# A change to a kernel

A Trainium2 kernel in raw Bass. Each change is traced through the code before it is run; then its result is given, and at the end why.

## The inputs

From the reference program:

~~~python
kernel_name = 'mk_adj_resnorm_d2_adj_r2_696db3'
~~~

The reference program's inputs, by name, type and shape:

~~~text
x: float32 [128, 128, 256]
adj: float32 [128, 128]
L0_gnn_weight: float32 [256, 256]
L0_gnn_bias: float32 [256]
L1_gnn_w3_w: float32 [256, 512]
L1_gnn_w3_b: float32 [256]
L1_gnn_u3_w: float32 [256, 256]
L1_gnn_u3_b: float32 [256]
L1_gnn_w4_w: float32 [256, 512]
L1_gnn_w4_b: float32 [256]
L1_gnn_w5_w: float32 [256, 512]
L1_gnn_w5_b: float32 [256]
L1_gnn_u5_w: float32 [256, 256]
L1_gnn_u5_b: float32 [256]
~~~

## The kernel

This version passes the check below. Parts that the changes do not touch are left out, as marked.

~~~python
from contextlib import ExitStack
import concourse.bass as bass
from concourse import mybir
F32 = mybir.dt.float32
F32R = mybir.dt.float32r
ALU = mybir.AluOpType
ACT = mybir.ActivationFunctionType
P = 128
G = 4
C = 2
Q = 32
BLOCKS = P // Q
STEPS = 3
EPS = 1e-5
def gnn_kernel(nc, x, adj_t, w0, b0, w3_t, w4_t, w5_t, u3_t, u5_t, biases, out):
    B, N, D = x.shape
    assert N == P and D == C * P and B % G == 0
    GROUPS = B // G
    COLS = G * N
    WIDE = C * COLS
    RUN = G * Q
    MOVED = 16 * BLOCKS
    X_RING = 4
    H_RING = 8
    NAT_RING = 8
    FOUR = 4
    ROUND = FOUR * STEPS
    SLOTS = GROUPS * STEPS
    LAST = GROUPS - 1
# ... lines 30 to 63 left out
    LAST_RESULT, LAST_STORE = 2, 3
    LATE = GROUPS - FOUR
    END = output_slot(LAST) + LAST_STORE
# ... lines 67 to 73 left out
    out_groups = out.rearrange("(n b) m d -> n m b d", b=G)
    with ExitStack() as ctx:
        def sb(name, shape, dt=F32):
            return ctx.enter_context(nc.sbuf_tensor(name, shape, dt))
        def sem(name):
            return ctx.enter_context(nc.semaphore(name))
# ... lines 80 to 88 left out
        ident = sb("ident", [P, P])
        minus_half, minus_one, eps = sb("minus_half", [P, G]), sb("minus_one", [P, G]), sb("eps", [P, G])
# ... lines 91 to 99 left out
        h_t = some(H_RING, sb, "h_t", [P, BLOCKS, C, RUN])
        h_hi, h_lo = sb("h_hi", [P, C, COLS], F32R), sb("h_lo", [P, C, COLS], F32R)
        h_blocks = some(2, sb, "h_blocks", [P, BLOCKS, C * RUN])
        h_landed = some(2, sb, "h_landed", [P, BLOCKS, C, RUN])
        nat_hi, nat_lo = sb("nat_hi", [P, C, COLS], F32R), sb("nat_lo", [P, C, COLS], F32R)
        a_blocks, a_landed = sb("a_blocks", [P, BLOCKS, C, RUN]), sb("a_landed", [P, BLOCKS, C, RUN])
        a_hi, a_lo = some(2, sb, "a_hi", [P, C, COLS], F32R), some(2, sb, "a_lo", [P, C, COLS], F32R)
        rh = sb("rh", [P, C, COLS])
        rh_hi, rh_lo = sb("rh_hi", [P, C, COLS], F32R), sb("rh_lo", [P, C, COLS], F32R)
        z_sb, hv = sb("z_sb", [P, C, COLS]), sb("hv", [P, C, COLS])
        result = some(2, sb, "result", [P, G, D])
        def as_weights(buffer):
            return buffer[:, :, :].rearrange("p b (k o) -> p (b k) o", o=D)
        w_raw = {"w3": as_weights(result[0]), "w4": as_weights(result[1]), "w5": as_weights(h_blocks[0])}
        u_raw = {"u3": as_weights(h_blocks[1])[:, 0:C, :], "u5": as_weights(h_blocks[1])[:, C:2 * C, :]}
        gate_raw = {**{n: w[:, 0:C, :] for n, w in w_raw.items()}, **u_raw}
        def norm_buffers(name):
            return (sb(name + "_sums", [P, G, 6]), sb(name + "_meanvar", [P, G, 2]),
                    sb(name + "_var_eps_sb", [P, G]), sb(name + "_rstd_sb", [P, G]),
                    sb(name + "_mean_rstd", [P, G]), sb(name + "_shift", [P, G]))
# ... lines 120 to 126 stand in the diff
        h_scratch, a_scratch = some(2, scratch, "h_scratch"), some(2, scratch, "a_scratch")
        def bank_pair(name):
            return ctx.enter_context(nc.psum_tensor(name, [P, C, COLS], F32))
        ps_r, ps_h, ps_a, ps_l = bank_pair("ps_r"), bank_pair("ps_h"), bank_pair("ps_a"), bank_pair("ps_l")
        first_state = {g: h_t[(g + 2) % H_RING] for g in (LAST - 1, LAST)}
        last_sum = a_blocks[:, :, :, :].rearrange("p j c x -> p (j c x)").rearrange("p (c x) -> p c x", c=C)
        last_result = x_in[LAST % X_RING]
        def batches_first(c):
            return last_sum[:, c, :].rearrange("p (b j e) -> p j b e", j=BLOCKS, e=Q)
        def quadrants_first(tensor, c):
            return tensor[:, c, :].rearrange("p (j b e) -> p j b e", j=BLOCKS, e=Q)
        def by_node(ps):
            return ps[:, :, :].rearrange("p c (b d) -> p (c b) d", d=D)
# ... lines 140 to 143 left out
        def by_batch_and_chunk(tensor):
            return tensor[:, :, :].rearrange("p c (r n) -> p (c r) n", n=N)
        def in_batches(h0):
            return h0[:, :, :, :].rearrange("p i c x -> p (i c x)").rearrange("p (b d) -> p b d", d=D)
        def first_banks(g):
            return (ps_a, ps_l, ps_h, ps_l)[g] if g < FOUR else ps_l
        def first_parts(g):
            return (nat_hi, nat_lo) if g in (1, 3) else (ax_hi, ax_lo)
        def batch_bank(b):
            return (ps_h, ps_r)[b // C][:, b % C, 0:C * N].rearrange("p (c n) -> p c n", c=C)
        def half_bank(half):
            return ps_l[:, half, :].rearrange("p (c x) -> p c x", c=C)
        def chunks_first(tensor):
            return tensor[:, :, :, :].rearrange("p j c x -> p c j x")
        def in_quadrants(tensor):
# ... lines 159 to 164 stand in the diff
        bias_spread, bias_ready, ones_ready = sem("bias_spread"), sem("bias_ready"), sem("ones_ready")
        gate_in = {n: sem(n + "_in") for n in NAMES}
        x_half = sem("x_half")
        x_summed, x_centred, x_spread_ready = sem("x_summed"), sem("x_centred"), sem("x_spread_ready")
        x_eps_added, x_rstd_ready, x_scaled = sem("x_eps_added"), sem("x_rstd_ready"), sem("x_scaled")
        out_summed, out_centred, out_spread_ready = sem("out_summed"), sem("out_centred"), sem("out_spread_ready")
        out_eps_added, out_rstd_ready, out_scaled = sem("out_eps_added"), sem("out_rstd_ready"), sem("out_scaled")
# ... lines 172 to 175 left out
        x_loaded, out_stored = some(X_RING, sem, "x_loaded"), some(2, sem, "out_stored")
        h0_written, h0_moved = sem("h0_written"), sem("h0_moved")
        h0_again = {g: sem(f"h0_again_{g}") for g in (LAST - 1, LAST)}
        last_stored = sem("last_stored")
# ... lines 180 to 186 left out
        biases_ready, norm_constants = sem("biases_ready"), sem("norm_constants")
# ... lines 188 to 191 left out
        r_ready, z_ready, hv_ready = sem("r_ready"), sem("z_ready"), sem("hv_ready")
        h0_ready, out_ready = sem("h0_ready"), sem("out_ready")
        ax_lo_ready, nat_lo_ready, h_lo_ready = sem("ax_lo_ready"), sem("nat_lo_ready"), sem("h_lo_ready")
        a_lo_ready, rh_ready, rh_lo_ready = sem("a_lo_ready"), sem("rh_ready"), sem("rh_lo_ready")
        diff_ready, scaled_ready, h_ready = sem("diff_ready"), sem("scaled_ready"), sem("h_ready")
        a_blocks_ready, h_blocks_ready = sem("a_blocks_ready"), sem("h_blocks_ready")
        h0_blocks_ready = sem("h0_blocks_ready")
        y_added, h0_stats, h0_var, rows_ready = sem("y_added"), sem("h0_stats"), sem("h0_var"), sem("rows_ready")
        last_ops, last_ready, last_t_done, last_stats = (sem("last_ops"), sem("last_ready"), sem("last_t_done"),
# ... lines 201 to 209 stand in the diff
        out_var_eps, out_rstd, out_mean, out_shift = (sem("out_var_eps"), sem("out_rstd"), sem("out_mean"),
                                                      sem("out_shift"))
        block = ctx.enter_context(nc.Block())
        @block.sync
        def _(sp):
            def weights(w):
                return w.rearrange("(c p) o -> p c o", p=P)
            def load_gate(name, w):
                sp.dma_start(w_raw[name] if name in w_raw else u_raw[name], weights(w)).then_inc(gate_in[name], 16)
            def load(g):
                if g >= X_RING:
                    sp.wait_ge(h0_ready, g - X_RING + 1)
                sp.dma_start(x_in[g % X_RING][:, :, :], x_groups[g]).then_inc(x_loaded[g % X_RING], 16)
            def to_dram(dst, blocks, written):
                sp.dma_start(dst, blocks).then_inc(written, 16)
            def to_quadrants(landed, src, moved):
                by_target = src.rearrange("(i q) j e -> j q i e", q=Q)
# ... lines 227 to 229 left out
            def write_a(s):
                n = s - FOUR
                half = n % 2
                sp.wait_ge(a_blocks_ready, n + 1)
                if n >= 2:
                    sp.wait_ge(a_moved[half], (n // 2) * MOVED)
                to_dram(a_scratch[half], a_blocks[:, :, :, :].rearrange("p j c x -> p j (c x)"), a_written[half])
            def read_a(s):
                n = s - FOUR
                half = n % 2
                sp.wait_ge(a_written[half], (n // 2 + 1) * 16)
                sp.wait_ge(a_lo_ready, s)
                to_quadrants(a_landed[:, :, :, :], a_scratch[half], a_moved[half])
            def write_h(m):
                half = m % 2
                sp.wait_ge(h_blocks_ready, m + 1)
                if m >= 2:
                    sp.wait_ge(h_moved[half], (m // 2) * MOVED)
                to_dram(h_scratch[half], h_blocks[half][:, :, :], h_written[half])
            def read_h(m):
                half = m % 2
                sp.wait_ge(h_written[half], (m // 2 + 1) * 16)
                if m >= 2:
                    g, t = MOVES[m - 2]
                    if t < STEPS - 1:
                        sp.wait_ge(nat_lo_ready, slot_of(g, t + 1) - FOUR + 1)
                    else:
                        sp.wait_ge(res_added, g + 1)
                to_quadrants(h_landed[half][:, :, :, :], h_scratch[half], h_moved[half])
            def write_h0(g):
                sp.wait_ge(h0_blocks_ready, g + 1)
                if g >= 1:
                    sp.wait_ge(h0_moved, g * MOVED)
                if g - 1 in h0_again:
                    sp.wait_ge(h0_again[g - 1], MOVED)
                to_dram(h0_scratch, h0_blocks[:, :, :], h0_written)
            def read_h0(g):
                sp.wait_ge(h0_written, (g + 1) * 16)
                if g >= H_RING:
                    sp.wait_ge(h_blocks_ready, nth_move[g - H_RING, STEPS - 1] + 1)
                to_quadrants(h_t[g % H_RING][:, :, :, :], h0_scratch, h0_moved)
            def read_h0_again(g):
                sp.wait_ge(h_blocks_ready, nth_move[g + 2 - H_RING, STEPS - 1] + 1)
                to_quadrants(first_state[g][:, :, :, :], h0_scratch, h0_again[g])
            def write_x(g):
                n = g - FOUR
                sp.wait_ge(x_blocks_ready, n + 1)
                if n >= 1:
                    sp.wait_ge(x_moved, n * MOVED)
                to_dram(x_scratch, flat_blocks(a_blocks).rearrange("p (i x) -> p i x", i=BLOCKS)
                        if turned_in_a_blocks(g) else h0_blocks[:, :, :], x_written)
            def read_x(g):
                sp.wait_ge(x_written, (g - FOUR + 1) * 16)
                if g >= H_RING:
                    sp.wait_ge(h_blocks_ready, nth_move[g - H_RING, STEPS - 1] + 1)
                to_quadrants(h_t[g % H_RING][:, :, :, :], x_scratch, x_moved)
# ... lines 286 to 295 stand in the diff
            sp.dma_start(x_in[0][:, G // 2:G, :], x_groups[0][:, G // 2:G, :]).then_inc(x_loaded[0], 16)
            load(1)
            load(2)
            load_gate("w4", w4_t)
# ... lines 300 to 304 left out
            sp.dma_start(bias_in[:, :, :], biases).then_inc(gate_bias_in, 16)
# ... lines 306 to 309 left out
            for s in range(END + 1):
                h0_next = group_at(s, BLOCKS_AT, 1) if s + 1 >= FOUR else s + 1
                x_next = group_at(s, TURN, 1)
                if FOUR <= s + 1 < SLOTS:
# ... lines 314 to 320 left out
                if FOUR <= s + 1 < SLOTS:
                    read_a(s + 1)
                if h0_next is not None:
                    read_h0(h0_next)
                if x_next is not None:
                    read_x(x_next)
# ... lines 327 to 333 stand in the diff
                    write_h(nth_move[at(s - 1)])
                    read_h(nth_move[at(s - 1)])
# ... lines 336 to 342 stand in the diff
        def _(pe):
            def split_product(psum, name, hi, lo, start, stop, signal=None, wait=None, outputs=range(C)):
                w_hi, w_lo = gate_hi[name], gate_lo[name]
                for o in outputs:
# ... lines 347 to 414 left out
            def graph_by_features(g):
# ... lines 416 to 420 left out
                rows = in_batches(h0_nat[FOUR + g])
# ... lines 422 to 468 left out
            def candidate_product(s):
# ... lines 470 to 473 left out
                else:
                    pe.wait_ge(hv_ready, 2 * s)
                split_product(ps_h, "w5", a_hi[half], a_lo[half], True, False)
            def gates(s):
# ... lines 478 to 483 left out
                def rh_parts(k, c):
                    if k == 0:
                        pe.wait_ge(rh_hi_ready, 2 * s + c + 1)
                    if k == 2:
                        pe.wait_ge(rh_lo_ready, 2 * s + c + 1)
# ... lines 489 to 501 left out
            pe.matmul(ps_l[:, 0, 0:D], ones[:, :], bias_one[:, :], start=True, stop=True).then_inc(bias_spread, 1)
# ... lines 503 to 521 left out
            for s in range(1, SLOTS):
                if s + 1 < SLOTS:
# ... lines 524 to 528 left out
                r_product(s)
                candidate_product(s)
                gates(s)
            pe.wait_ge(ident_ready, 1)
# ... lines 533 to 541 stand in the diff
                return act.activation(dst, src, ACT.Copy)
            def first_batch_high(b):
                act.wait_ge(ax_done, b + 1)
                copy(ax_hi[:, :, b * N:(b + 1) * N], batch_bank(b)).then_inc(ax_hi_ready, 1)
            def first_graph_high(g):
                hi, _ = first_parts(g)
# ... lines 548 to 552 left out
            def bias_rows():
                act.wait_ge(bias_spread, 1)
                copy(bias_row[:, :], ps_l[:, 0, 0:D]).then_inc(bias_ready, 1)
            def turned_high(g):
                act.wait_ge(y_done, after(g - 1))
                act.wait_ge(x_moved, (g - FOUR + 1) * MOVED)
                copy(by_batch_and_chunk(ax_hi).rearrange("p r (j e) -> p j r e", e=Q),
                     h_t[g % H_RING][:, :, :, :].rearrange("p j c (b e) -> p j (c b) e", e=Q)).then_inc(xt_hi_ready, 1)
# ... lines 561 to 568 stand in the diff
                total.then_inc(ready, 1)
            def spreads(rows, squares, neg_mean, into, ready):
                for b in range(G):
                    spread = act.activation(squares(b), rows(b), ACT.Square, bias=neg_mean[:, b:b + 1],
                                            scale=1.0 / 16, accum_out=into[:, b:b + 1])
# ... lines 574 to 584 left out
            def result_totals(g):
                if g < LATE:
# ... lines 587 to 591 left out
            def result_spreads(g):
                act.wait_ge(out_centred, min(g, LATE) + 1)
                if g >= 2:
                    act.wait_ge(out_stored[g % 2], (g // 2) * 16)
                spreads(lambda b: rows_of(result_rows(g), b), lambda b: result_batch(g, b), out_pass[1], out_pass[2], out_spread_ready)
            def first_norm(g):
# ... lines 598 to 601 left out
                _, _, _, rstd, _, shift = h0_norm
                for b in range(G):
                    if g < FOUR:
                        nm = act.activation(in_batches(h0_nat[FOUR + g])[:, b, :], x_in[g % X_RING][:, b, :],
                                            ACT.Identity, bias=shift[:, b:b + 1], scale=rstd[:, b:b + 1])
                    else:
                        nm = act.activation(rows_of(h0_nat[g % NAT_RING], b),
                                            x_in[g % X_RING][:, b, :].rearrange("p (c i f) -> p c i f", c=C, f=Q),
                                            ACT.Identity, bias=shift[:, b:b + 1], scale=rstd[:, b:b + 1])
                nm.then_inc(h0_ready, 1)
            ROWS = (2, 4, 6, 7)
            def first_rows(g):
                act.wait_ge(h0_ready, g + 1)
                for b in range(G):
                    cp = copy(rows_of(h0_nat[g], b), in_batches(h0_nat[FOUR + g])[:, b, :].rearrange(
# ... lines 617 to 643 stand in the diff
                    act.wait_ge(a_done, s)
                else:
                    act.wait_ge(y_done, after(FOUR - 1))
                if t == 0:
# ... lines 648 to 654 left out
            def state_high(s):
# ... lines 656 to 664 left out
                copy(in_quadrants(h_hi), chunks_first(h_t[g % H_RING])).then_inc(h_hi_ready, 1)
            def graph_high(s):
# ... lines 667 to 669 left out
                if n < 0:
                    act.wait_ge(a_done, s + 1)
                    copy(a_hi[half][:, :, :], ps_a[:, :, :]).then_inc(a_hi_ready, 1)
                else:
                    act.wait_ge(a_moved[n % 2], (n // 2 + 1) * MOVED)
                    copy(in_quadrants(a_hi[half]), chunks_first(a_landed)).then_inc(a_hi_ready, 1)
            def gate_high(name):
                copy(gate_hi[name][:, :, :], gate_raw[name]).then_inc(gates_hi_ready, 1)
            def reset_gate(s):
                for c in range(C):
                    act.wait_ge(r_done, 2 * s + c + 1)
                    act.activation(rh[:, c, :], ps_r[:, c, :], ACT.Sigmoid, bias=bias_r[:, c:c + 1]).then_inc(r_ready, 1)
            def reset_high(s):
                for c in range(C):
                    act.wait_ge(rh_ready, 2 * s + c + 1)
                    copy(rh_hi[:, c, :], rh[:, c, :]).then_inc(rh_hi_ready, 1)
            def update_gate(s):
                if s >= 1:
                    act.wait_ge(h_ready, s)
                for c in range(C):
                    act.wait_ge(z_done, 2 * s + c + 1)
                    act.activation(z_sb[:, c, :], ps_r[:, c, :], ACT.Sigmoid, bias=bias_z[:, c:c + 1]).then_inc(z_ready, 1)
            def candidate(s, c):
                act.wait_ge(h_done, 2 * s + c + 1)
                act.activation(hv[:, c, :], ps_h[:, c, :], ACT.Tanh, bias=bias_h[:, c:c + 1]).then_inc(hv_ready, 1)
# ... lines 695 to 724 left out
            for s in range(END + 1):
# ... lines 726 to 746 left out
                if s + 1 < SLOTS:
# ... lines 748 to 755 left out
                if s < SLOTS - 1:
                    update_gate(s)
                if (g := group_at(s, MEASURE)) is not None:
                    first_spreads(g)
                for g in early_output_at(s, MEAN):
# ... lines 761 to 771 stand in the diff
                    candidate(s, 0)
                if s == PRODUCT[FOUR] - 1:
                    turned_high(FOUR)
        @block.vector
        def _(dve):
            def low_part(dst, full, hi):
                return dve.tensor_tensor(dst, full, hi.bitcast(F32), ALU.subtract)
            def statistics(norm, rows, measured, aggregated, g, consumed, batches=range(G)):
                sums, meanvar = norm[0], norm[1]
                for b in batches:
                    st = dve.bn_stats(sums[:, b, :], rows(b))
                st.then_inc(measured, 1)
                if g >= 1:
                    dve.wait_ge(consumed, g)
                dve.wait_ge(measured, g + 1)
                for b in range(G):
                    mv = dve.bn_aggr(meanvar[:, b, :], sums[:, b, :])
                mv.then_inc(aggregated, 1)
# ... lines 790 to 793 left out
            def first_half_sum():
                rows, half = x_in[0], G // 2
                dve.wait_ge(y_done, 1)
                dve.wait_ge(half_biased, 1)
                dve.tensor_tensor(rows[:, 0:half, :], by_node(ps_a)[:, 0:half, :], rows[:, 0:half, :],
                                  ALU.add).then_inc(y_added, 1)
# ... lines 800 to 804 left out
                dve.tensor_tensor(rows[:, half:G, :], by_node(ps_a)[:, half:G, :], rows[:, half:G, :],
                                  ALU.add).then_inc(y_added, 1)
# ... lines 807 to 834 left out
            def first_sum(g):
                rows = x_in[g % X_RING]
# ... lines 837 to 842 left out
            def first_blocks(g):
# ... lines 844 to 849 left out
                if g < FOUR:
                    rows = in_batches(h0_nat[FOUR + g])
                    by_batch = h0_blocks[:, :, :].rearrange("p i (c b f) -> p b c i f", c=C, f=Q)
                    for b in range(G):
                        tr = dve.transpose(by_batch[:, b], rows[:, b, :].rearrange("p (c i f) -> p c i f", c=C, f=Q))
                else:
                    tr = dve.transpose(h0_blocks[:, :, :].rearrange("p i (x f) -> p (i x) f", f=Q),
                                       h0_nat[g % NAT_RING][:, :, :, :].rearrange("p i c (b f) -> p (i c b) f", f=Q))
                tr.then_inc(h0_blocks_ready, 1)
            def residual(g):
# ... lines 860 to 865 left out
                rows = result_rows(g)
# ... lines 867 to 871 left out
                sums, meanvar = out_norm[0], out_norm[1]
                for b in range(G):
                    st = dve.bn_stats(sums[:, b, :], rows_of(rows, b))
# ... lines 875 to 877 left out
                for b in range(G):
                    mv = dve.bn_aggr(meanvar[:, b, :], sums[:, b, :])
                mv.then_inc(out_var, 1)
            def graph_blocks(s):
# ... lines 882 to 887 left out
                tr = dve.transpose(flat_blocks(a_blocks).rearrange("p (x e) -> p x e", e=Q),
# ... lines 889 to 895 left out
            def state_low(s):
                dve.wait_ge(h_hi_ready, s + 1)
                low_part(in_quadrants(h_lo), chunks_first(h_t[at(s)[0] % H_RING]),
                         in_quadrants(h_hi)).then_inc(h_lo_ready, 1)
            def graph_low(s):
                half = s % 2
                dve.wait_ge(a_hi_ready, s + 1)
                if s < FOUR:
                    low_part(a_lo[half][:, :, :], ps_a[:, :, :], a_hi[half][:, :, :]).then_inc(a_lo_ready, 1)
                else:
                    low_part(in_quadrants(a_lo[half]), chunks_first(a_landed),
                             in_quadrants(a_hi[half])).then_inc(a_lo_ready, 1)
            def reset(s):
                g, t = at(s)
                for c in range(C):
                    dve.wait_ge(r_ready, 2 * s + c + 1)
                    dve.tensor_tensor(in_quadrants(rh)[:, c], in_quadrants(rh)[:, c], h_t[g % H_RING][:, :, c, :],
                                      ALU.mult).then_inc(rh_ready, 1)
                for c in range(C):
                    dve.wait_ge(rh_hi_ready, 2 * s + c + 1)
                    low_part(rh_lo[:, c, :], rh[:, c, :], rh_hi[:, c, :]).then_inc(rh_lo_ready, 1)
            def update(s):
                state = chunks_first(h_t[at(s)[0] % H_RING])
                dve.wait_ge(hv_ready, 2 * s + 2)
                dve.tensor_tensor(in_quadrants(hv), in_quadrants(hv), state, ALU.subtract).then_inc(diff_ready, 1)
                dve.wait_ge(z_ready, 2 * s + 2)
                dve.wait_ge(diff_ready, s + 1)
                dve.tensor_tensor(hv[:, :, :], hv[:, :, :], z_sb[:, :, :], ALU.mult).then_inc(scaled_ready, 1)
                dve.wait_ge(scaled_ready, s + 1)
                if at(s) == (LAST - 1, STEPS - 1):
                    dve.wait_ge(with_first, 1)
                    dve.tensor_tensor(state, in_quadrants(hv), chunks_first(first_state[LAST - 1]),
                                      ALU.add).then_inc(h_ready, 1)
                else:
                    dve.tensor_tensor(state, in_quadrants(hv), state, ALU.add).then_inc(h_ready, 1)
            def state_blocks(g, t):
# ... lines 932 to 936 left out
                dve.transpose(h_blocks[half][:, :, :].rearrange("p j (x f) -> p (j x) f", f=Q),
                              h_t[g % H_RING][:, :, :, :].rearrange("p j c (b e) -> p (j c b) e", e=Q)
                              ).then_inc(h_blocks_ready, 1)
            def last_prepare():
                s = SLOTS - 1
                state = chunks_first(h_t[LAST % H_RING])
                dve.wait_ge(z_ready, 2 * s + 2)
                dve.tensor_tensor(in_quadrants(rh)[:, 1], in_quadrants(z_sb)[:, 1], state[:, 1],
                                  ALU.mult).then_inc(last_ops, 1)
                dve.wait_ge(last_ops, 1)
                dve.wait_ge(with_first, 2)
                dve.tensor_tensor(in_quadrants(rh)[:, 1], chunks_first(first_state[LAST])[:, 1], in_quadrants(rh)[:, 1],
# ... lines 949 to 993 stand in the diff
            dve.wait_ge(w0_hi_ready, 1)
            low_part(w0_lo[:, :, :], w0_raw[:, :, :], w0_hi[:, :, :]).then_inc(w0_ready, 1)
            for b in range(G):
# ... lines 997 to 1015 left out
            dve.tensor_tensor(bias_h[:, :], bias_in[:, 2, :], bias_in[:, 4, :], ALU.add).then_inc(biases_ready, 1)
            for s in range(END + 1):
# ... lines 1018 to 1052 left out
                    turned_low(g)
                for g in output_at(s, SUM_UP):
                    residual(g)
                if s == SLOTS - 1:
# ... lines 1057 to 1062 stand in the diff
            pool.memset(minus_half[:, :], -0.5)
            pool.memset(minus_one[:, :], -1.0)
            pool.memset(to_neg_mean[:, :], -1.0 / (16 * D))
            pool.memset(sixteen[:, :], 16.0)
            pool.memset(ones[:, :], 1.0).then_inc(ones_ready, 1)
            pool.memset(eps[:, :], EPS).then_inc(norm_constants, 1)
            pool.wait_ge(norm_constants, 1)
            def add_bias(g):
                if g == 0:
                    pool.wait_ge(bias_ready, 1)
                    for half, done in ((slice(0, G // 2), half_biased), (slice(G // 2, G), x_biased)):
                        pool.wait_ge(ax_done, half.stop)
                        pool.tensor_tensor(x_in[0][:, half, :], x_in[0][:, half, :],
                                           bias_row[:, :].unsqueeze(1).to_broadcast([P, G // 2, D]),
                                           ALU.add).then_inc(done, 1)
                    return
                pool.wait_ge(ax_done, summed(g))
                pool.tensor_tensor(x_in[g % X_RING][:, :, :], x_in[g % X_RING][:, :, :],
                                   bias_row[:, :].unsqueeze(1).to_broadcast([P, G, D]), ALU.add).then_inc(x_biased, 1)
            def add_bias_in_halves(g, s):
                rows = x_in[g % X_RING]
                pool.wait_ge(x_blocks_ready, g - FOUR + 1)
                for half, (produced, done) in enumerate(((a_done, s + 2), (h_ready, s))):
                    pool.wait_ge(produced, done)
                    b = slice(half * G // 2, (half + 1) * G // 2)
                    add = pool.tensor_tensor(rows[:, b, :], rows[:, b, :],
                                             bias_row[:, :].unsqueeze(1).to_broadcast([P, G // 2, D]), ALU.add)
                    add.then_inc(half_biased if half == 0 else x_biased, 1)
            def centre(buffers, n, summed, centred):
                total, neg_mean, _ = buffers
                pool.wait_ge(summed, n + 1)
                pool.tensor_tensor(neg_mean[:, :], total[:, :], to_neg_mean[:, :], ALU.mult).then_inc(centred, 1)
            def scale_of_passes(norm, buffers, n, spread_ready, eps_added, rstd_ready, scaled, shift_ready):
                _, _, var_eps, rstd, mean_rstd, shift = norm
                _, neg_mean, spread = buffers
                pool.wait_ge(spread_ready, n + 1)
                pool.tensor_tensor(var_eps[:, :], spread[:, :], eps[:, :], ALU.add).then_inc(eps_added, 1)
                pool.wait_ge(eps_added, n + 1)
                pool.tensor_tensor(rstd[:, :], var_eps[:, :], minus_half[:, :], ALU.pow).then_inc(rstd_ready, 1)
                pool.wait_ge(rstd_ready, n + 1)
                pool.tensor_tensor(mean_rstd[:, :], neg_mean[:, :], rstd[:, :], ALU.mult).then_inc(scaled, 1)
                pool.wait_ge(scaled, n + 1)
                pool.tensor_tensor(shift[:, :], mean_rstd[:, :], sixteen[:, :], ALU.mult).then_inc(shift_ready, 1)
            def scale_and_shift(norm, g, var_ready, eps_added, rstd_ready, mean_ready, shift_ready, used, earlier):
                _, meanvar, var_eps, rstd, mean_rstd, shift = norm
                pool.wait_ge(var_ready, g + 1)
                if earlier >= 1:
                    pool.wait_ge(used, earlier)
                pool.tensor_tensor(var_eps[:, :], meanvar[:, :, 1], eps[:, :], ALU.add).then_inc(eps_added, 1)
                pool.wait_ge(eps_added, g + 1)
                pool.tensor_tensor(rstd[:, :], var_eps[:, :], minus_half[:, :], ALU.pow).then_inc(rstd_ready, 1)
                pool.wait_ge(rstd_ready, g + 1)
# ... lines 1115 to 1120 stand in the diff
                pool.wait_ge(h_ready, slot_of(g, STEPS - 2) + 1)
                pool.wait_ge(h0_again[g], MOVED)
                pool.tensor_tensor(first_state[g][:, :, :, :], first_state[g][:, :, :, :], h_t[g % H_RING][:, :, :, :],
                                   ALU.add).then_inc(with_first, 1)
            def add_halves(name):
                pool.wait_ge(gate_in[name], 16)
                w = w_raw[name]
                pool.tensor_tensor(w[:, 0:C, :], w[:, 0:C, :], w[:, C:2 * C, :], ALU.add).then_inc(gate_sum[name], 1)
# ... lines 1129 to 1139 left out
            pool.tensor_tensor(gate_raw["w3"], gate_raw["w3"], gate_raw["w4"], ALU.subtract).then_inc(gate_sum["w3"], 1)
# ... lines 1141 to 1143 left out
            pool.affine_select(out=ident[:, :], in_=ident[:, :], compare_op=ALU.not_equal, fill=1.0, base=0,
                               pattern=[[-1, P]], channel_multiplier=1).then_inc(ident_ready, 1)
            for s in range(END + 1):
                for g in first_state:
# ... lines 1148 to 1151 left out
                if (g := group_at(s, MEASURE)) is not None:
                    centre(x_pass, g - FOUR, x_summed, x_centred)
                    scale_of_passes(h0_norm, x_pass, g - FOUR, x_spread_ready, x_eps_added, x_rstd_ready, x_scaled,
                                    h0_shift)
                for g in early_output_at(s, SPREAD):
                    scale_of_passes(out_norm, out_pass, g, out_spread_ready, out_eps_added, out_rstd_ready, out_scaled,
# ... lines 1158 to 1172 stand in the diff
    import concourse.bacc as bacc
    from concourse.bass_utils import run_bass_kernel_spmd
    def t(a):
        return np.ascontiguousarray(np.asarray(a).T)
# ... lines 1177 to 1195 left out
~~~

## The check

Each version is built for the chip and then run in the instruction-level simulator with its race detector on. The run must end, and the outputs must be finite and agree with the reference within bounds. A version can fail by a data race, a semaphore race, a deadlock, NaN or inf, wrong values, a read of memory that it has not written, or a refusal by the build. The simulator fills memory that was never written with NaN and refuses most reads of bytes that still belong to an earlier tile.

## Change 1, to the kernel above

~~~diff
--- before.py
+++ after.py
@@ -120,7 +120,9 @@
         h0_norm, out_norm = norm_buffers("h0"), norm_buffers("out")
         def pass_buffers(name):
             return sb(name + "_total", [P, G]), sb(name + "_neg_mean", [P, G]), sb(name + "_spread", [P, G])
-        late_norm = (None, None) + tuple(sb(f"late_{n}", [P, G]) for n in ("var_eps", "rstd", "mean_rstd", "shift"))
+        late_var_eps, late_rstd_sb, late_neg_mean, last_neg_mean = (
+            sb(n, [P, G]) for n in ("late_var_eps_sb", "late_rstd_sb", "late_neg_mean", "last_neg_mean"))
+        last_sums = sb("last_sums", [P, G, C, 6])
         x_pass, out_pass = pass_buffers("x"), pass_buffers("out")
         to_neg_mean, sixteen = sb("to_neg_mean", [P, G]), sb("sixteen", [P, G])
         h0_scratch, x_scratch = scratch("h0_scratch"), scratch("x_scratch")
@@ -159,6 +161,12 @@
             return tensor[:, :, :].rearrange("p c (j x) -> p c j x", j=BLOCKS)
         def result_rows(g):
             return h0_nat[g % NAT_RING] if g < LAST - 1 else h_landed[nth_move[g, STEPS - 1] % 2]
+        def result_batch(g, b):
+            return result[g % 2][:, b, :].rearrange("p (c i f) -> p c i f", c=C, f=Q)
+        def last_rows(b):
+            return ps_l[:, :, b * P:(b + 1) * P]
+        def last_result_batch(b):
+            return last_result[:, b, :].rearrange("p (c f) -> p c f", c=C)
         def rows_of(tensor, b):
             return tensor[:, :, :, b * Q:(b + 1) * Q].rearrange("p i c f -> p c i f")
         adj_in, w0_in, bias_in_s, gate_bias_in = sem("adj_in"), sem("w0_in"), sem("bias_in_s"), sem("gate_bias_in")
@@ -201,9 +209,12 @@
                                                          sem("last_stats"))
         with_first, last_var = sem("with_first"), sem("last_var")
         last_half, last_out = sem("last_half"), sem("last_out")
-        late_shift, late_half = sem("late_shift"), sem("late_half")
-        last_var_eps, last_rstd, last_mean, last_shift = (sem("last_var_eps"), sem("last_rstd"), sem("last_mean"),
-                                                          sem("last_shift"))
+        last_var_eps, last_rstd, last_centred, last_shifted = (sem("last_var_eps"), sem("last_rstd"),
+                                                               sem("last_centred"), sem("last_shifted"))
+        late_eps_added, late_rstd, late_centred, late_shifted = (sem("late_eps_added"), sem("late_rstd"),
+                                                                 sem("late_centred"), sem("late_shifted"))
+        late_half, late_out, third_last_out = sem("late_half"), sem("late_out"), sem("third_last_out")
+        last_prepared = sem("last_prepared")
         res_added, out_stats, out_var = sem("res_added"), sem("out_stats"), sem("out_var")
         x_biased = sem("x_biased")
         h0_var_eps, h0_rstd, h0_mean, h0_shift = sem("h0_var_eps"), sem("h0_rstd"), sem("h0_mean"), sem("h0_shift")
@@ -286,10 +297,20 @@
             def store_last():
                 sp.wait_ge(last_half, 1)
                 sp.dma_start(out_groups[LAST][:, 0:G // 2, :], last_result[:, 0:G // 2, :]).then_inc(last_stored, 16)
+                sp.wait_ge(last_out, 1)
+                sp.dma_start(out_groups[LAST][:, G // 2:G, :], last_result[:, G // 2:G, :]).then_inc(last_stored, 16)
+            def store_late():
+                g = LAST - 1
+                sp.wait_ge(late_half, 1)
+                sp.dma_start(out_groups[g][:, 0:G // 2, :], result[g % 2][:, 0:G // 2, :]).then_inc(out_stored[g % 2], 16)
+                sp.wait_ge(late_half, 2)
+                sp.wait_ge(late_out, 1)
+                sp.dma_start(out_groups[g][:, G // 2:G, :], result[g % 2][:, G // 2:G, :]).then_inc(out_stored[g % 2], 16)
             def store(g):
-                sp.wait_ge(out_ready, g + 1)
-                if g == LAST - 1:
-                    sp.wait_ge(late_half, 1)
+                if g == LAST - 2:
+                    sp.wait_ge(third_last_out, 1)
+                else:
+                    sp.wait_ge(out_ready, g + 1)
                 sp.dma_start(out_groups[g], result[g % 2][:, :, :]).then_inc(out_stored[g % 2], 16)
             sp.dma_start(x_in[0][:, 0:G // 2, :], x_groups[0][:, 0:G // 2, :]).then_inc(x_half, 16)
             sp.dma_start(w0_raw[:, :, :], weights(w0)).then_inc(w0_in, 16)
@@ -327,7 +348,8 @@
                 if h0_next in first_state:
                     read_h0_again(h0_next)
                 for g in result_at(s, STORE, LAST_STORE):
-                    store(g)
+                    if g < LAST - 1:
+                        store(g)
                 if (g := group_at(s, TURN, -2)) is not None and g >= FOUR + 2:
                     load(g)
                 if 1 <= s <= SLOTS and at(s - 1)[1] < STEPS - 1:
@@ -336,7 +358,8 @@
                 for g in output_at(s, 0):
                     write_h(nth_move[g, STEPS - 1])
             store_last()
-            sp.wait_ge(out_stored[0], 16 * (GROUPS // 2))
+            store_late()
+            sp.wait_ge(out_stored[0], 16 * (GROUPS // 2 + 1))
             sp.wait_ge(out_stored[1], 16 * (GROUPS // 2 - 1))
             sp.wait_ge(last_stored, 32)
         @block.tensor
@@ -533,9 +556,8 @@
             for c in range(C):
                 pe.wait_ge(last_ready, c + 1)
                 for b in range(G):
-                    tr = pe.transpose(by_node(ps_l)[:, b, c * P:(c + 1) * P], last_sum[:, c, b * N:(b + 1) * N],
-                                      ident[:, :])
-            tr.then_inc(last_t_done, 1)
+                    tr = pe.transpose(last_rows(b)[:, c, :], last_sum[:, c, b * N:(b + 1) * N], ident[:, :])
+                tr.then_inc(last_t_done, 1)
         @block.scalar
         def _(act):
             def copy(dst, src):
@@ -561,8 +583,6 @@
             def product_high(g):
                 act.wait_ge(xw_done, g - FOUR + 1)
                 copy(flat(ax_hi), flat(ps_l)).then_inc(xw_hi_ready, 1)
-            def result_batch(g, b):
-                return result[g % 2][:, b, :].rearrange("p (c i f) -> p c i f", c=C, f=Q)
             def totals(rows, into, ready):
                 for b in range(G):
                     total = act.activation(rows(b), rows(b), ACT.Identity, accum_out=into[:, b:b + 1])
@@ -617,27 +637,41 @@
                         "p (c i f) -> p c i f", c=C, f=Q))
                 cp.then_inc(rows_ready, 1)
             def result_norm(g):
-                if g < LAST - 1:
-                    act.wait_ge(out_shift, g + 1)
-                else:
-                    act.wait_ge(late_shift, 1)
+                act.wait_ge(out_shift, g + 1)
                 if g >= 2:
                     act.wait_ge(out_stored[g % 2], (g // 2) * 16)
-                _, _, _, rstd, _, shift = out_norm if g < LAST - 1 else late_norm
-                for b in range(G if g < LAST - 1 else G // 2):
+                _, _, _, rstd, _, shift = out_norm
+                for b in range(G):
                     nm = act.activation(result[g % 2][:, b, :].rearrange("p (c i f) -> p c i f", c=C, f=Q),
                                         rows_of(result_rows(g), b),
                                         ACT.Identity, bias=shift[:, b:b + 1], scale=rstd[:, b:b + 1])
                 nm.then_inc(out_ready, 1)
+            def late_centre():
+                act.wait_ge(out_summed, LATE + 1)
+                act.activation(out_pass[1][:, :], out_pass[0][:, :], ACT.Copy, scale=-1.0 / (16 * D)).then_inc(out_centred, 1)
+                act.activation(late_neg_mean[:, :], out_pass[0][:, :], ACT.Copy, scale=-1.0 / D).then_inc(late_centred, 1)
+            def last_centre():
+                act.wait_ge(last_centred, 1)
+                for b in range(G // 2, G):
+                    ce = act.activation(last_result_batch(b), last_rows(b), ACT.Identity, bias=last_neg_mean[:, b:b + 1])
+                ce.then_inc(last_shifted, 1)
             def last_norm():
-                act.wait_ge(last_shift, 1)
-                _, _, _, rstd, _, shift = h0_norm
+                rstd = h0_norm[3]
+                act.wait_ge(last_shifted, 1)
+                act.wait_ge(last_rstd, 1)
                 for b in range(G // 2, G):
-                    nm = act.activation(last_result[:, b, :], by_node(ps_l)[:, b, :],
-                                        ACT.Identity, bias=shift[:, b:b + 1], scale=rstd[:, b:b + 1])
+                    nm = act.activation(last_result[:, b, :], last_result[:, b, :], ACT.Copy, scale=rstd[:, b:b + 1])
                 nm.then_inc(last_out, 1)
-                act.wait_ge(last_out, 1)
-                act.dma_start(out_groups[LAST][:, G // 2:G, :], last_result[:, G // 2:G, :]).then_inc(last_stored, 16)
+            def late_norm():
+                g, b = LAST - 1, G - 1
+                act.wait_ge(late_centred, 1)
+                act.wait_ge(out_spread_ready, LATE + 1)
+                act.activation(result_batch(g, b), rows_of(result_rows(g), b), ACT.Identity,
+                               bias=late_neg_mean[:, b:b + 1]).then_inc(late_shifted, 1)
+                act.wait_ge(late_shifted, 1)
+                act.wait_ge(late_rstd, 1)
+                act.activation(result_batch(g, b), result_batch(g, b), ACT.Copy,
+                               scale=late_rstd_sb[:, b:b + 1]).then_inc(late_out, 1)
             def node_high(s):
                 n, (g, t) = s - FOUR, at(s)
                 if n >= 1:
@@ -761,11 +795,14 @@
                     result_totals(g)
                 if s == SLOTS:
                     result_totals(LAST - 1)
+                    late_centre()
                     result_spreads(LAST - 1)
+                    last_centre()
+                    last_norm()
+                    late_norm()
                 for g in result_at(s, RESULT, LAST_RESULT):
-                    result_norm(g)
-                if s == END - 1:
-                    last_norm()
+                    if g < LAST - 2:
+                        result_norm(g)
                 if s == SLOTS - 1:
                     update_gate(s)
                 if s < SLOTS:
@@ -949,45 +986,52 @@
                                   ALU.subtract).then_inc(last_ops, 1)
             def last_update():
                 s = SLOTS - 1
-                state = chunks_first(h_t[LAST % H_RING])
-                dve.wait_ge(hv_ready, 2 * s + 1)
-                dve.tensor_tensor(in_quadrants(hv)[:, 0], in_quadrants(hv)[:, 0], state[:, 0],
-                                  ALU.subtract).then_inc(last_ops, 1)
-                dve.wait_ge(last_ops, 3)
-                dve.tensor_tensor(hv[:, 0, :], hv[:, 0, :], z_sb[:, 0, :], ALU.mult).then_inc(last_ops, 1)
-                dve.wait_ge(last_ops, 4)
-                dve.tensor_tensor(batches_first(0), quadrants_first(hv, 0),
-                                  first_state[LAST][:, :, 0, :].rearrange("p j (b e) -> p j b e", e=Q),
-                                  ALU.add).then_inc(last_ready, 1)
-                dve.wait_ge(hv_ready, 2 * s + 2)
-                dve.tensor_tensor(hv[:, 1, :], hv[:, 1, :], z_sb[:, 1, :], ALU.mult).then_inc(last_ops, 1)
-                dve.wait_ge(last_ops, 5)
-                dve.tensor_tensor(batches_first(1), quadrants_first(hv, 1), quadrants_first(rh, 1),
-                                  ALU.add).then_inc(last_ready, 1)
+                for c in range(C):
+                    dve.wait_ge(hv_ready, 2 * s + c + 1)
+                    dve.wait_ge(z_ready, 2 * s + c + 1)
+                    dve.tensor_tensor(hv[:, c, :], hv[:, c, :], z_sb[:, c, :], ALU.mult).then_inc(last_ops, 1)
+                    dve.wait_ge(last_ops, 3 + c)
+                    if c == 0:
+                        dve.wait_ge(last_prepared, 2)
+                    dve.tensor_tensor(batches_first(c), quadrants_first(hv, c), quadrants_first(rh, c),
+                                      ALU.add).then_inc(last_ready, 1)
             def last_statistics():
-                sums, meanvar, _, rstd, _, _ = h0_norm
-                dve.wait_ge(last_t_done, 1)
+                meanvar = h0_norm[1]
+                for c in range(C):
+                    dve.wait_ge(last_t_done, c + 1)
+                    for b in range(G):
+                        st = dve.bn_stats(last_sums[:, b, c, :], last_rows(b)[:, c, :])
+                    st.then_inc(last_stats, 1)
+                dve.wait_ge(last_stats, C)
                 for b in range(G):
-                    st = dve.bn_stats(sums[:, b, :], by_node(ps_l)[:, b, :])
-                st.then_inc(last_stats, 1)
-                dve.wait_ge(last_stats, 1)
+                    mv = dve.bn_aggr(meanvar[:, b, :], last_sums[:, b, :, :].rearrange("p c x -> p (c x)"))
+                mv.then_inc(last_var, 1)
+                dve.wait_ge(last_var, 1)
+                dve.wait_ge(norm_constants, 1)
+                dve.tensor_tensor(last_neg_mean[:, :], meanvar[:, :, 0], minus_one[:, :], ALU.mult).then_inc(last_centred, 1)
+            def third_last_rows():
+                g = LAST - 2
+                dve.wait_ge(out_rstd, g - LATE + 1)
+                dve.wait_ge(out_stored[g % 2], (g // 2) * 16)
                 for b in range(G):
-                    mv = dve.bn_aggr(meanvar[:, b, :], sums[:, b, :])
-                mv.then_inc(last_var, 1)
-                g, rows = LAST - 1, result_rows(LAST - 1)
-                dve.wait_ge(late_shift, 1)
-                dve.wait_ge(out_stored[g % 2], (g // 2) * 16)
-                for b in range(G // 2, G):
-                    nm = dve.tensor_scalar(result[g % 2][:, b, :].rearrange("p (c i f) -> p c i f", c=C, f=Q),
-                                           rows_of(rows, b), late_norm[3][:, b:b + 1], late_norm[5][:, b:b + 1],
-                                           ALU.mult, ALU.add)
-                nm.then_inc(late_half, 1)
-                dve.wait_ge(last_var, 1)
+                    nm = dve.tensor_scalar(result_batch(g, b), rows_of(result_rows(g), b), out_norm[1][:, b, 0:1],
+                                           out_norm[3][:, b:b + 1], ALU.subtract, ALU.mult)
+                nm.then_inc(third_last_out, 1)
+            def last_half_rows():
                 dve.wait_ge(last_rstd, 1)
                 for b in range(G // 2):
-                    nm = dve.tensor_scalar(last_result[:, b, :], by_node(ps_l)[:, b, :], meanvar[:, b, 0:1],
-                                           rstd[:, b:b + 1], ALU.subtract, ALU.mult)
+                    nm = dve.tensor_scalar(last_result_batch(b), last_rows(b), h0_norm[1][:, b, 0:1],
+                                           h0_norm[3][:, b:b + 1], ALU.subtract, ALU.mult)
                 nm.then_inc(last_half, 1)
+            def late_rows():
+                g = LAST - 1
+                dve.wait_ge(late_centred, 1)
+                dve.wait_ge(late_rstd, 1)
+                for b in range(G - 1):
+                    nm = dve.tensor_scalar(result_batch(g, b), rows_of(result_rows(g), b), late_neg_mean[:, b:b + 1],
+                                           late_rstd_sb[:, b:b + 1], ALU.add, ALU.mult)
+                    if b >= 1:
+                        nm.then_inc(late_half, 1)
             def gate_low(name):
                 dve.wait_ge(gates_hi_ready, NAMES.index(name) + 1)
                 low_part(gate_lo[name][:, :, :], gate_raw[name], gate_hi[name][:, :, :]).then_inc(gates_ready, 1)
@@ -1057,6 +1101,9 @@
                     last_prepare()
                 if s == SLOTS:
                     last_statistics()
+                    third_last_rows()
+                    last_half_rows()
+                    late_rows()
         @block.gpsimd
         def _(pool):
             pool.memset(ident[:, :], 0.0).then_inc(idle_ready, 1)
@@ -1115,6 +1162,22 @@
                 pool.tensor_tensor(mean_rstd[:, :], meanvar[:, :, 0], rstd[:, :], ALU.mult).then_inc(mean_ready, 1)
                 pool.wait_ge(mean_ready, g + 1)
                 pool.tensor_tensor(shift[:, :], mean_rstd[:, :], minus_one[:, :], ALU.mult).then_inc(shift_ready, 1)
+            def scale_alone(variances, var_eps, rstd, measured, count, eps_added, rstd_ready):
+                pool.wait_ge(measured, count)
+                pool.tensor_tensor(var_eps[:, :], variances, eps[:, :], ALU.add).then_inc(eps_added, 1)
+                pool.wait_ge(eps_added, 1)
+                pool.tensor_tensor(rstd[:, :], var_eps[:, :], minus_half[:, :], ALU.pow).then_inc(rstd_ready, 1)
+            def last_prepare_first():
+                s = SLOTS - 1
+                state = chunks_first(h_t[LAST % H_RING])
+                pool.wait_ge(rh_lo_ready, 2 * s + 1)
+                pool.wait_ge(z_ready, 2 * s + 1)
+                pool.tensor_tensor(in_quadrants(rh)[:, 0], in_quadrants(z_sb)[:, 0], state[:, 0],
+                                   ALU.mult).then_inc(last_prepared, 1)
+                pool.wait_ge(last_prepared, 1)
+                pool.wait_ge(with_first, 2)
+                pool.tensor_tensor(in_quadrants(rh)[:, 0], chunks_first(first_state[LAST])[:, 0],
+                                   in_quadrants(rh)[:, 0], ALU.subtract).then_inc(last_prepared, 1)
             def first_scale(g):
                 scale_and_shift(h0_norm, g, h0_var, h0_var_eps, h0_rstd, h0_mean, h0_shift, h0_ready, g)
             def add_first_state(g):
@@ -1158,15 +1221,14 @@
                                     out_shift)
                 for g in early_output_at(s, MEAN):
                     centre(out_pass, g, out_summed, out_centred)
-                if s == SLOTS:
-                    centre(out_pass, LATE, out_summed, out_centred)
-                    scale_of_passes(late_norm, out_pass, LATE, out_spread_ready, out_eps_added, out_rstd_ready, out_scaled,
-                                    late_shift)
+                if s == SLOTS - 1:
+                    last_prepare_first()
                 for g in output_at(s, SUM_UP):
                     if LATE <= g < LAST - 1:
                         scale_and_shift(out_norm, g - LATE, out_var, out_var_eps, out_rstd, out_mean, out_shift,
                                         out_ready, g)
-            scale_and_shift(h0_norm, 0, last_var, last_var_eps, last_rstd, last_mean, last_shift, None, 0)
+            scale_alone(h0_norm[1][:, :, 1], h0_norm[2], h0_norm[3], last_var, 1, last_var_eps, last_rstd)
+            scale_alone(out_pass[2][:, :], late_var_eps, late_rstd_sb, out_spread_ready, LATE + 1, late_eps_added, late_rstd)
 def kernel(x, adj, L0_gnn_weight, L0_gnn_bias, L1_gnn_w3_w, L1_gnn_w3_b, L1_gnn_u3_w, L1_gnn_u3_b, L1_gnn_w4_w,
            L1_gnn_w4_b, L1_gnn_w5_w, L1_gnn_w5_b, L1_gnn_u5_w, L1_gnn_u5_b):
     import numpy as np
~~~

### Trace

1. Hunks in order.
 - Buffers: `late_norm` goes (four [P,G]); `late_var_eps`, `late_rstd_sb`, `late_neg_mean`, `last_neg_mean` and `last_sums` [P,G,C,6] come.
 - Views: `result_batch` moves up; `last_rows(b)` = `ps_l[:, :, b*P:(b+1)*P]`; `last_result_batch`.
 - Semaphores: three removed (`late_shift`, `last_mean`, `last_shift`), nine added.
 - SP: `store_last` gains its second half; `store_late` stores group LAST-1 in halves on `out_stored[0]`; `store` skips LAST-1; the final count rises.
 - PE: last transposes go to `last_rows(b)[:, c, :]`, one `last_t_done` per c.
 - ACT: `result_norm` stops at LAST-3; `late_centre`, `last_centre`, `last_norm`, `late_norm` run at SLOTS.
 - DVE: `last_update` reshaped; statistics per chunk; `third_last_rows`, `last_half_rows`, `late_rows`.
 - Pool: `scale_alone` twice at the tail, `last_prepare_first` at SLOTS-1, late centring removed.

2. Space and counts. Four [P,G] buffers replace four, and `last_sums` adds 4*2*6*4 = 192 bytes. Six more semaphores is a small growth. No sum is made here.

3. Does `last_ops` still count right? `last_prepare` gives 1 and 2. `last_update` c=0 gives 3 and waits 3; c=1 gives 4 and waits 4. Chunk 0 of rh comes from Pool, covered by `dve.wait_ge(last_prepared, 2)`. Both chunks form z*hv + (first_state - z*state), where first_state already holds state. The value is right.

4. May Pool overwrite rh chunk 0? Its wait `rh_lo_ready, 2*s+1` follows the DVE low part of that chunk, which itself waited for `rh_hi_ready`. `z_ready, 2*s+1` covers `z_sb[:, 0]`. `with_first` 2 is raised by Pool's own `add_first_state`, called from the loop head; its exact slot is left out. All operands are SBUF, so Pool can reach them.

5. Does Pool block itself at SLOTS-1? It waits for z, and ACT's `update_gate` follows that trip's `result_norm`. With LAST_RESULT = 2, the norm in that trip would be an earlier group whose `out_shift` came on a previous Pool trip. The offset table is left out; nothing printed makes a cycle.

6. `out_centred` now has two incrementing engines. Pool gives LATE increments; ACT's earlier `result_spreads(g)` waited for each, up to LATE. ACT's own increment then makes LATE+1, and `out_spread_ready, LATE+1` follows. The overwritten `out_pass[1]` was last read by Pool for LATE-1, before the `out_shift` that ACT waited on in `result_norm(LATE-1)`. Closed.

7. Third-last group, g = LAST-2. LATE = LAST-3, so `out_rstd` is awaited at 2, matching the second late `scale_and_shift`. Stores of parity 1 before it number g//2. `out_ready` ends at LAST-2, and Pool's wait for g = LAST-2 is met by `result_norm(LAST-3)`. SP uses `third_last_out` for this store. Closed.

8. Late group. `late_rows` handles b = 0, 1, 2 and increments `late_half` at b = 1 and b = 2; `late_norm` handles b = 3. SP stores 0:2 after one increment and 2:4 after two plus `late_out`. `result_spreads` used the same result buffer as scratch; `late_rstd` follows `out_spread_ready, LATE+1`, so the DVE writes are ordered behind it. Final `out_stored[0]` is GROUPS/2 + 1 transfers, one group being split; parity 1 has GROUPS/2 - 1. No intermediate wait looks at that split pair. Closed.

9. Numbers. Mean is total/D, the spread is the sum of ((x-mean)/16)^2 with D = 256, and `late_neg_mean` uses -1/D. `bn_aggr` takes 12 statistics from two equal 128-wide chunks. `last_neg_mean` reads `minus_one` behind `norm_constants`. The values agree.

10. PSUM in the transposes. `ps_l` is [P, 2, 512] fp32, so index c is one 2 KiB bank. PE writes bank 1 while DVE reads bank 0 statistics after `last_t_done` 1. Different banks, so this overlap is safe.

11. PSUM afterwards. The old `by_node(ps_l)` put batches 0 and 1 in bank 0 and batches 2 and 3 in bank 1. DVE read 0:2 and ACT read 2:4, so their unordered reads were in disjoint banks. The new `last_rows(b)` takes columns b*128..b*128+127 of both banks. DVE `last_half_rows` reads columns 0:256 of banks 0 and 1; ACT `last_centre` reads columns 256:512 of banks 0 and 1.

12. Is anything ordering these two? ACT starts at `last_centred` 1. DVE, after raising it, runs `third_last_rows`, then waits only for `last_rstd` 1. Pool's `last_rstd` depends on `last_var`, not on ACT. `last_shifted`, raised after ACT's PSUM reads, is awaited only by ACT. In reverse, ACT does not wait for `last_half`. So they are unordered on all 128 partitions. The Trainium skill's page "PSUM — Partial Sum Buffer" says ScalarE and VectorE in one bank and quadrant at once collide, two reads and disjoint columns included.

13. Can they meet in time? ACT may be late: before `last_centre` it runs four totals, two small activations and four squares. DVE has four `tensor_scalar` calls between, and Pool two small operations. Nothing excludes an overlap. An ordering-based check would catch it on any schedule; a time-based one only when they overlap.

14. Remaining places. ACT's in-place `last_norm` waits on `last_shifted` and `last_rstd`. `last_result` halves are disjoint between ACT and DVE. The tail has no circular wait: `last_var` leads to `last_rstd`, then both consumers; `late_rstd` follows `out_spread_ready`, which ACT gives before `last_centre`.

15. Weighing. Counts, values and the tail order close. What stands is the unordered ACT and DVE reading of both `ps_l` banks, created by the new layout. The forecast is a PSUM bank conflict reported as a race, with doubt about whether two reads are flagged by the check.

Verdict before the run: it fails with a data race (chance of passing: 36 in 100).

### Result

The version failed with a data race.

~~~text
PsumBankConflict: PSUM bank conflict (core 0): DVE READ(ps_l) and the earlier Activation READ(ps_l) both use PSUM bank 6, partitions 0-31, and nothing orders them: the earlier instruction is Activation instruction #1847 and engine DVE is only synchronized with Activation instructions through #1835.
Prior Instruction I-14925 : ACT Activation out=[dt.float32@x_in_d_set+768:[[1024, 128], [1, 256]]] in=[dt.float32@ps_l_set+384:[[1024, 128], [512, 2], [1, 128]], dt.float32@last_neg_mean_set+3:[[4, 128], [1, 1]], 1, 0] func=ActivationFunctionType.Identity  update:S[last_shifted]++1
Current Instruction I-18158 : DVE TensorScalarPtr wait:S[last_rstd]>=1 out=[dt.float32@x_in_d_set:[[1024, 128], [1, 256]]] in=[dt.float32@ps_l_set:[[1024, 128], [512, 2], [1, 128]], dt.float32@h0_meanvar_set:[[8, 128], [1, 1]], dt.float32@h0_rstd_sb_set:[[4, 128], [1, 1]]] op0=AluOpType.subtract reverse0=False op1=AluOpType.mult reverse1=False apply_transpose=False is_tensor_scalar_addr=False is_scalar_tensor_tensor=False is_tensor_tensor_scan=False negate_second_output=False 
~~~

## Trying a fix

Steps 11 to 13 found it. DVE's `TensorScalarPtr` on `ps_l` is `last_half_rows`; Activation #1847, updating `last_shifted`, is `last_centre`. DVE is synchronized only through #1835, so both banks need `last_shifted` awaited before DVE reads.

~~~diff
--- before.py
+++ after.py
@@ -1019,4 +1019,5 @@
                 nm.then_inc(third_last_out, 1)
             def last_half_rows():
+                dve.wait_ge(last_shifted, 1)
                 dve.wait_ge(last_rstd, 1)
                 for b in range(G // 2):
~~~

`last_shifted` is raised on the last activation of `last_centre`, after its final read of `ps_l`, so all four DVE-ACT pairings become ordered. The wait closes no cycle: ACT needs `last_centred`, which DVE raises before, and the failing run had already executed `last_centre`. The count stays at one. What remains is a fault in the late group's stores or buffers that the first report hid; their counts and orders close on paper. Chance of passing: 88 in 100.

The patched version passed the check.

The run confirms that waiting for `last_shifted` orders the two `ps_l` readers, closes no cycle and uncovers no further fault; the patched version was not run on a chip. It cures the fault and keeps the change. It gives up the overlap of `last_half_rows`, and of `late_rows` queued behind it, with `last_centre`. A wait of ACT for `last_half` before `last_centre` would also order them; that was not tried.

## Why change 1 failed

The rule is in the Trainium skill's page "PSUM — Partial Sum Buffer": ScalarE and VectorE reads of one bank and quadrant at the same time raise `PSUM_COLLISION` and mostly return wrong data. Before the change, `by_node(ps_l)` split the batches between banks as the engines split them, so no wait was needed. On a chip the two reads would collide whenever they overlap in time; this was not run on one.

The trace in hindsight. The forecast was right, and by the reported cause. Step 11 decided it by laying out old and new columns per bank, and step 12 by showing that `last_rstd` does not depend on ACT's `last_centre`; both conclusions hold. The words "not on ACT" in step 12 are too wide, since `last_var` follows earlier ACT work through `hv_ready`, but none of that work is `last_centre`. The result settles the doubt of step 15: two reads are flagged, on the ground that nothing orders them. Steps 4 and 5 leaned on left-out lines, the slot of `add_first_state` and the offset table; the patched version passed with both as they were. The trace named no second fault, and none showed.

To carry over. When a change re-slices a PSUM view that two engines read or write with nothing ordering them, list the banks and 32-partition quadrants each engine touches before and after; disjoint columns inside one bank and quadrant do not keep the engines apart.
